# A change to a kernel

A Trainium2 kernel in raw Bass. Each change is traced through the code before it is run; then its result is given, and at the end why.

## The inputs

From the reference program:

~~~python
kernel_name = 'mk_conv_preact_d4_conv_nchw64_r2_c9aec5'
~~~

The reference program's inputs, by name, type and shape:

~~~text
x: float32 [4, 32, 96, 96]
L0_conv_w_qkv: float32 [96, 32]
L0_conv_rel_h: float32 [1, 14, 1, 4]
L0_conv_rel_w: float32 [1, 1, 14, 4]
L1_conv_W_ih: float32 [512, 32]
L1_conv_W_hh: float32 [512, 128]
L1_conv_b_ih: float32 [512]
L1_conv_b_hh: float32 [512]
L1_conv_W_lin: float32 [32, 128]
L1_conv_b_lin: float32 [32]
L2_conv_p_w: float32 [18, 32, 3, 3]
L2_conv_p_b: float32 [18]
L2_conv_m_w: float32 [9, 32, 3, 3]
L2_conv_m_b: float32 [9]
L2_conv_conv_w: float32 [32, 32, 3, 3]
L3_conv_M: float32 [8, 8]
~~~

## The kernel

This version passes the check below. Parts that the changes do not touch are left out, as marked.

~~~python
import itertools
from contextlib import ExitStack
import concourse.bass as bass
from concourse import mybir
F32 = mybir.dt.float32
BF16 = mybir.dt.bfloat16
I32 = mybir.dt.int32
U32 = mybir.dt.uint32
ALU = mybir.AluOpType
ACT = mybir.ActivationFunctionType
AX = mybir.AxisListType
P = 128
B, C, H, W = 4, 32, 96, 96
J = 4
R = H // J
HALO = 3
XR = R + 2 * HALO
GN_EPS = 1e-5
BLOCK = 8
WIN = BLOCK + 2 * HALO
HEADS = 4
D = C // HEADS
NB = 6
KEYS = WIN * WIN
HKEYS = KEYS // 2
HWIN = WIN // 2
QS = BLOCK * BLOCK
SCOLS = NB * BLOCK + 2 * HALO
NTERM = 6
ROWS = NTERM * 2 * D
NT = R // BLOCK
# ... lines 32 to 38 stand in the diff
HID = 128
CHUNKS = ((0, 8), (8, 24), (24, 48), (48, 96))
CHUNK = max(b - a for a, b in CHUNKS)
LIN = 8
GATE_OF = (1, 2, 0, 3)
BOTH_GATE_OF = (2, 0, 1, 3)
WARM = 4
HIST = 16
NTAP = 9
PADW = W + 2
NOFF = 2 * NTAP
NOUT = NOFF + NTAP
BLK = 32
NCOL = W // BLK
TROWS = R + 2
TABLE = TROWS * PADW * J
MROWS = 8
CH = MROWS * NCOL
OFFSET_ROWS = ((4, 8, 8, 4), (8, 8, 8), (8, 8, 8), (8, 8, 8))
CHUNK_OF = [(p, sum(rows[:m]), rows[m]) for p, rows in enumerate(OFFSET_ROWS) for m in range(len(rows))]
CHUNKS_UPTO = [sum(len(rows) for rows in OFFSET_ROWS[:p]) for p in range(B + 1)]
UNITS = R * NCOL
UNIT_AT = [(n, u) for n, (_, _, rows) in enumerate(CHUNK_OF) for u in range(rows * NCOL)]
GUNITS = NCOL
NGRP = UNITS // GUNITS
GN = GUNITS * BLK
ADDS = 2
NADD = NGRP // ADDS
SLOTS2 = 4
RING = 6
TURNS = [(r, r + 1) for r in range(1, R + 2, 2)] + [(0,)]
# ... lines 70 to 75 left out
FIRST = 4
# ... lines 77 to 107 left out
def due_parts():
    stages = [(6 + 3 * NU + W + prep_points(0), 0)]
    for p in range(1, B):
        stages += [(6 + 3 * NU, ATTENDED[p]), (W, STEPPED[p]), (prep_points(p), PREPARED[p])]
    stages += [(NT + 1, SHARED[0]), (NT + 1, SHARED[1]), (REST[0], SHARED[1] + REST[0]), (NT + 1, SHARED[2]),
               (REST[1] - FLUSH, B * UNITS), (FLUSH, B * UNITS)]
# ... lines 114 to 120 left out
def convolution_points(due):
    convolve_at, add_at = [], []
    for k in range(B * NGRP):
        at = first_point(due, GUNITS * (k + 1)) + 2
        if k % ADDS == 0 and k:
            at = max(at, add_at[-1] + 1)
        convolve_at.append(at)
        if k % ADDS == ADDS - 1:
            add_at.append(at + 2)
# ... lines 130 to 140 left out
def network(nc, x_in, l0, l1, l2, l3, out):
# ... lines 142 to 145 left out
    tables = [nc.dram_tensor(f"sample_table{p}", [TABLE, 4 * C], F32, kind="Internal").ap() for p in range(B)]
    k_parts = nc.dram_tensor("k_parts", [2, P, NTERM, NB * KEYS], BF16, kind="Internal").ap()
    q_parts = nc.dram_tensor("q_parts", [2, P, NTERM, NB * 2 * QS], BF16, kind="Internal").ap()
    x_parts = nc.dram_tensor("x_parts", [P, 3, W, R], BF16, kind="Internal").ap()
    ctx = ExitStack()
    with ctx:
        def sb(name, shape, dt=F32, where=ctx):
            return where.enter_context(nc.sbuf_tensor(name, shape, dt))
        def sem(name):
            return ctx.enter_context(nc.semaphore(name))
        x = sb("x", [P, B, XR, W])
# ... lines 157 to 167 left out
        blin = sb("blin", [P, 1])
        wout = sb("wout", [P, NTAP, J * C])
# ... lines 170 to 181 left out
        conv_stats = sb("conv_stats", [P, B, 6 * NADD])
        index = sb("index", [P, SLOTS2, CH, NTAP], I32)
        weight = sb("weight", [P, SLOTS2, CH, NTAP, 4])
        got = sb("got", [P, RING, NTAP, 4 * C])
        red = sb("red", [P, NTAP, 2 * C])
        samp = sb("samp", [P, NTAP, C])
        turned = sb("turned", [P, 2, NTAP, GN])
        scratch = weight[:, :, :, :, :].rearrange("p m u n q -> p (m u n q)")
# ... lines 190 to 195 left out
        with ExitStack() as a0:
# ... lines 197 to 204 left out
            v = sb("v", [HKEYS, 2, NB * 2, J, HEADS, D + 1], where=a0)
            pt = sb("pt", [HKEYS, PSLOTS, 2, 2, 2 * QS], where=a0)
# ... lines 207 to 210 left out
        with ExitStack() as a1:
            xs = sb("xs", [P, J, W, R], BF16, where=a1)
            xn = sb("xn", [P, CHUNK, R], where=a1)
            part = sb("part", [P, 3, CHUNK, R], BF16, where=a1)
# ... lines 215 to 218 left out
            hist = sb("hist", [HID, HIST, W], where=a1)
            ones = sb("ones", [96, 2 * W], BF16, where=a1)
            whh = sb("whh", [HID, 4 * HID], where=a1)
            wlin = sb("wlin", [HID, C], where=a1)
        with ExitStack() as a2:
            near = sb("near", [P, TROWS + 1, PADW + 1], where=a2)
            tab = sb("tab", [PADW, TROWS, J, 4 * C], where=a2)
            base = sb("base", [P, UNITS, NOFF], where=a2)
            cw = sb("cw", [P, NTAP, J * BLK], where=a2)
            ot = sb("ot", [P, CH * BLK], where=a2)
            raw = sb("raw", [P, CH, BLK], where=a2)
            pos = sb("pos", [P, CH, NOFF], where=a2)
            posi = sb("posi", [P, CH, NOFF], I32, where=a2)
            flo = sb("flo", [P, CH, NOFF], where=a2)
            gt = sb("gt", [P, CH, NOFF], where=a2)
            frac = sb("frac", [P, CH, NOFF], where=a2)
            rest = sb("rest", [P, CH, NOFF], where=a2)
            mask = sb("mask", [P, CH, NTAP], where=a2)
            mx0 = sb("mx0", [P, CH, NTAP], where=a2)
            mx1 = sb("mx1", [P, CH, NTAP], where=a2)
        with ExitStack() as a3:
            xr = sb("xr", [P, 2, NPAIR, P], where=a3)
            xt = sb("xt", [P, 2, NPAIR, P], where=a3)
        bank0 = ctx.enter_context(nc.psum_tensor("bank0", [P, 512], F32))
        gates_all = ctx.enter_context(nc.psum_tensor("gates", [P, 2048], F32))
        last = [ctx.enter_context(nc.psum_tensor(f"bank{i}", [P, 512], F32)) for i in range(5, 8)]
        bank = [bank0[:, :]] + [gates_all[:, 512 * i:512 * (i + 1)] for i in range(4)] + [b[:, :] for b in last]
        out_ps = [bank[0][:, ADDS * GN * i:ADDS * GN * (i + 1)] for i in range(2)]
        mean_ps = bank[0][:, 2 * ADDS * GN:2 * ADDS * GN + 1]
        var_ps = bank[0][:, 2 * ADDS * GN + 1:2 * ADDS * GN + 2]
        s_ps = bank[1:3]
        st_ps = bank[3:6]
        pv_ps = bank[6]
        misc_ps = bank[7]
# ... lines 253 to 261 stand in the diff
        quart_in = sem("quart_in")
        consts_in = sem("consts_in")
        later_in = sem("later_in")
        temps_in = sem("temps_in")
        pool_step = sem("pool_step")
        weights_ready = sem("weights_ready")
        fills_set = sem("fills_set")
        pool_passed = sem("pool_passed")
        pv_zero = sem("pv_zero")
        stats_done = sem("stats_done")
        gn_aggr = sem("gn_aggr")
        gn_mean = sem("gn_mean")
        gn_step = sem("gn_step")
        gn_dev = sem("gn_dev")
        gn_var = sem("gn_var")
        gn_std = sem("gn_std")
        gn_ready = sem("gn_ready")
        edges_zero = sem("edges_zero")
        pads_mean = sem("pads_mean")
        ones_set = sem("ones_set")
        ones_in = sem("ones_in")
        strip_ready = sem("strip_ready")
        win_ready = sem("win_ready")
        misc_done = sem("misc_done")
        k32_ready = sem("k32_ready")
        k_cast = sem("k_cast")
# ... lines 288 to 301 left out
        exp_done = sem("exp_done")
# ... lines 303 to 320 left out
        o_done = sem("o_done")
        if_done = sem("if_done")
        if_act = sem("if_act")
        f_act = sem("f_act")
        g_act = sem("g_act")
        i_act = sem("i_act")
        o_act = sem("o_act")
        prods_done = sem("prods_done")
        cell_done = sem("cell_done")
        tanh_done = sem("tanh_done")
        hid_done = sem("hid_done")
        lin_done = sem("lin_done")
        lin_added = sem("lin_added")
        halo_in = sem("halo_in")
        base_in = sem("base_in")
        taps_in = sem("taps_in")
        near_pads = sem("near_pads")
        near_ready = sem("near_ready")
        tab_turned = sem("tab_turned")
        tab_low = sem("tab_low")
        tab_high = sem("tab_high")
        tab_stored = sem("tab_stored")
        off_done = sem("off_done")
        off_out = sem("off_out")
        raw_done = sem("raw_done")
        mask_done = sem("mask_done")
# ... lines 347 to 352 stand in the diff
        samp_turned = sem("samp_turned")
        convolved = sem("convolved")
        rows_added = sem("rows_added")
        row_normed = sem("row_normed")
        row_turned = sem("row_turned")
        turned_out = sem("turned_out")
        row_multiplied = sem("row_multiplied")
        row_added = sem("row_added")
        out_stored = sem("out_stored")
        MATH = 21
        FIRST_CONSTS = 7
        LATER_CONSTS = 7
        TEMPS = 6
        def wait(eng, s, value):
            if value > 0:
                eng.wait_ge(s, value)
        def windows_of(strip_rows):
            (part, parts), (row, rows), (col, _) = strip_rows.ap
            return bass.AP(strip_rows.tensor, strip_rows.offset, [[part, parts], [BLOCK * col, NB], [row, rows], [col, WIN]])
        def image(p):
            return x[:, p, HALO:HALO + R, :]
        block = ctx.enter_context(nc.Block())
        @block.sync
        def _(sp):
            def load_x(p):
                for i in range(3):
                    rows = slice((0, 11, 19)[i], (11, 19, XR)[i])
                    sp.dma_start(x[:, p, rows, :], x_in[p, :, rows, :]).then_inc(x_loaded[p][i], 16)
            def store_k(p, G, i):
# ... lines 382 to 384 left out
                sp.dma_start(k_parts[G % 2, :, terms, :],
                             kp[:, i].rearrange("p b n -> p (b n)").unsqueeze(1).to_broadcast(
# ... lines 387 to 392 left out
            def stacks_free(p, G):
                for j in range(KR):
                    wait(sp, stacked[j], 32 * (NG * p + G - 1))
            def load_stack(p, U):
                G, j = U // J, U % J
                sp.wait_ge(parts_stored[G % 2], 16 * STORES * (NG // 2 * p + G // 2 + 1))
                wait(sp, st_done, NB * (NU * p + U - KR + 1))
# ... lines 400 to 407 left out
            def attention(p):
                wait(sp, tab_stored, 16 * len(TSTORES) * p)
# ... lines 410 to 434 left out
            def sequence_parts(p):
                sp.wait_ge(x_added, 2 * NG * (p + 1))
                for dst, src in ((whh[:, :], w_hh), (wlin[:, :], w_lin)):
# ... lines 438 to 446 left out
            def prepare(p):
                sp.wait_ge(lin_added, W // LIN * (p + 1))
                wait(sp, tab_stored, 16 * len(TSTORES) * p)
                sp.dma_start(base[:, :, :].rearrange("p u n -> p (u n)"), pix_base).then_inc(base_in, 16)
                sp.dma_start(cw[:, :, :].rearrange("p t o -> p (t o)"), conv_w).then_inc(taps_in, 16)
                sp.dma_start(x[C:P, p, HALO - 1, :], x[0:P - C, p, HALO + R - 1, :]).then_inc(halo_in, 16)
                sp.dma_start(x[0:P - C, p, HALO + R, :], x[C:P, p, HALO, :]).then_inc(halo_in, 16)
# ... lines 454 to 465 left out
            for dst, src in ((hrows[:, :, :, :, :].rearrange("p b k s c -> p (b k s c)"), head_rows),
                             (blin[:, :], b_lin), (wout[:, :, :].rearrange("p t o -> p (t o)"), out_w), (obias[:, :], out_bias)):
# ... lines 468 to 470 left out
            for p in range(1, B):
                load_x(p)
            for p in range(B):
# ... lines 474 to 476 left out
            for p in range(B):
                store_rows(p)
            sp.wait_ge(out_stored, 16 * NT * B)
        @block.gpsimd
        def _(pool):
# ... lines 482 to 508 left out
            for p in range(B):
                pool.wait_ge(tab_stored, 16 * len(TSTORES) * (p + 1))
                for u in range(UNITS):
                    uu = UNITS * p + u
                    chunk, i = UNIT_AT[uu]
                    if i == 0:
                        pool.wait_ge(index_ready, chunk + 1)
                    wait(pool, reduced, uu - RING + 1)
                    pool.sem_inc(pool_passed, 1)
                    for n in range(NTAP):
                        at = index[:, chunk % SLOTS2, i, n:n + 1].bitcast(U32)
                        pool.indirect_dma_start(
                            out=got[:, uu % RING, n, :], out_offset=None, in_=tables[p],
                            in_offset=bass.IndirectOffsetOnAxis(ap=at, axis=0)).then_inc(gathered[uu % RING], 16)
        @block.scalar
        def _(act):
# ... lines 525 to 537 left out
            def attention(p):
# ... lines 539 to 546 left out
                def read_q(G):
                    GG = NG * p + G
                    act.wait_ge(misc_done, NM * p + MISC_NUMBER["q", G, 0] + 1)
                    wait(act, q_split, GG)
# ... lines 551 to 554 left out
                def cast_q(G, i):
                    GG = NG * p + G
                    if i == 0:
                        wait(act, parts_stored[(GG - 1) % 2], 16 * STORES * ((GG - 1) // 2 + 1))
                        act.wait_ge(q32_ready, 2 * GG + 2)
                    else:
                        act.wait_ge(q_rest, GG + 1)
                    act.activation(qp[:, i], q32[:, :, :, :], ACT.Copy).then_inc(q_cast, 1)
                def cast_k(G, i):
                    GG = NG * p + G
                    if i == 0:
                        wait(act, parts_stored[(GG - 1) % 2], 16 * STORES * ((GG - 1) // 2 + 1))
                        act.wait_ge(k32_ready, 2 * GG + 2)
                    else:
                        act.wait_ge(k_rest, GG + 1)
                    act.activation(kp[:, i], k32[:, :, :], ACT.Copy).then_inc(k_cast, 1)
                def read_v(G, i):
                    act.wait_ge(misc_done, NM * p + MISC_NUMBER["v", G, i] + 1)
                    if NG * p + G >= 2:
                        act.wait_ge(pv_done, NB * (NU * p + J * (G - 1)))
                    act.activation(v[:, G % 2, 4 * i:4 * i + 4, :, :, 0:D].rearrange("p t b h d -> p t (b h) d"),
                                   misc_ps[0:HKEYS, :].rearrange("p (t m d) -> p t m d", t=4, d=D), ACT.Copy).then_inc(v_ready, 1)
                def read_o(G, i):
                    GG = NG * p + G
                    act.wait_ge(misc_done, NM * p + MISC_NUMBER["o", G, i] + 1)
                    wait(act, x_added, 2 * (GG - 1) + i + 1)
                    rows = last_ps[i] if G == NG - 1 else misc_ps
                    act.activation(sums_in[:, i].rearrange("p k n -> p (k n)"), rows[:, 0:NB * QS], ACT.Copy).then_inc(sums_in_done, 1)
                def exps(U, blk):
# ... lines 584 to 590 stand in the diff
                    act.wait_ge(consts_in, 16 * 6)
                act.activation(v[:, :, :, :, :, D:D + 1].rearrange("p l t b h d -> p (l t b h) d"),
                               ident[0:HKEYS, 0:1].unsqueeze(1).to_broadcast([HKEYS, 2 * NB * 2 * J * HEADS, 1]), ACT.Copy,
                               scale=0.0, bias=1.0).then_inc(ones_set, 1)
                windows(0)
                cast_k(0, 0)
                read_q(0)
                cast_q(0, 0)
                cast_k(0, 1)
                cast_q(0, 1)
                for i in range(3):
                    read_v(0, i)
                cast_k(1, 0)
                read_q(1)
                cast_q(1, 0)
                cast_k(1, 1)
                cast_q(1, 1)
                for U in range(NU):
                    G, b = U // J, U % J
                    for s in range(3):
                        exps(U, 2 * s)
                        exps(U, 2 * s + 1)
                        use = last_use(G, b, s)
                        if use and use[0] == "q":
                            read_q(use[1])
                        if use and use[0] == "o":
# ... lines 617 to 632 left out
            def lstm(p):
# ... lines 634 to 647 left out
                for t in range(W):
# ... lines 649 to 669 left out
                    for k, at in ((2, 2), (3, 10)):
                        if t in (at, at + 2):
                            cast_part(k, (t - at) // 2)
            def prepare(p):
# ... lines 674 to 685 left out
                def offsets(n):
                    wait(act, raw_done, n)
                    cols = CHUNK_OF[n][2] * NCOL * BLK // 2
                    for half in range(2):
                        act.wait_ge(off_done, 2 * n + half + 1)
                        act.activation(ot[:, cols * half:cols * (half + 1)], off_ps[half][:, 0:cols], ACT.Identity,
                                       bias=obias[:, 0:1]).then_inc(off_out, 1)
                def masks(n):
                    N = CHUNK_OF[n][2] * NCOL
                    act.wait_ge(raw_done, n + 1)
                    wait(act, chain, MATH * n)
# ... lines 697 to 699 left out
                wait(act, tab_stored, 16 * len(TSTORES) * p)
                for a in range(1, R, 8):
                    near_rows(a, a + 8)
                for i in range(len(TURNS)):
                    if i == 4:
                        act.wait_ge(halo_in, 32 * (p + 1))
                        near_rows(R + 1, R + 3)
# ... lines 707 to 711 left out
            def transform(p):
                def normed(r):
                    n = NT * p + r
                    wait(act, row_turned, n - 1)
# ... lines 716 to 718 left out
                def evacuate(r):
                    n = NT * p + r
                    act.wait_ge(row_turned, n + 1)
                    wait(act, row_multiplied, n - 1)
# ... lines 723 to 726 left out
                act.wait_ge(tab_stored, 16 * len(TSTORES) * B)
# ... lines 728 to 731 left out
            for p in range(B):
# ... lines 733 to 735 left out
            for p in range(B):
                transform(p)
        @block.vector
        def _(dve):
# ... lines 740 to 743 left out
            adds_done = 0
            def combine(p, kind, records):
                nonlocal gn_count
                i = gn_count
                par = p % 2
                dve.wait_ge(stats_done, records_made)
                of = conv_stats[:, p, 0:6 * records] if kind == 3 else stats[:, par, kind, 0:6 * records]
                dve.bn_aggr(mv[:, :], of).then_inc(gn_aggr, 1)
                dve.wait_ge(gn_mean, i + 1)
                dve.tensor_copy(mean[:, par, kind:kind + 1], mean_ps).then_inc(gn_step, 1)
                dve.wait_ge(gn_step, 3 * i + 1)
                dve.tensor_tensor(dev[:, :], mv[:, 0:1], mean[:, par, kind:kind + 1], ALU.subtract).then_inc(gn_step, 1)
                dve.wait_ge(gn_step, 3 * i + 2)
                dve.scalar_tensor_tensor(out=var[:, :], in0=dev[:, :], scalar=dev[:, 0:1], in1=mv[:, 1:2],
                                         op0=ALU.mult, op1=ALU.add).then_inc(gn_dev, 1)
                dve.wait_ge(gn_std, i + 1)
                dve.reciprocal(rstd[:, par, kind:kind + 1], std[:, :]).then_inc(gn_step, 1)
                dve.wait_ge(gn_step, 3 * i + 3)
                dve.scalar_tensor_tensor(out=shift[:, par, kind:kind + 1], in0=mean[:, par, kind:kind + 1], scalar=-1.0,
                                         in1=rstd[:, par, kind:kind + 1], op0=ALU.mult, op1=ALU.mult).then_inc(gn_ready, 1)
                gn_count += 1
                dve.wait_ge(gn_ready, gn_count)
            def record(p, kind, k, pixels):
                nonlocal records_made
                to = conv_stats[:, p, 6 * k:6 * k + 6] if kind == 3 else stats[:, p % 2, kind, 6 * k:6 * k + 6]
                dve.bn_stats(to, pixels).then_inc(stats_done, 1)
# ... lines 770 to 778 stand in the diff
                dve.wait_ge(weighted, uu + 1)
                dve.tensor_tensor(red[:, :, :], got[:, slot, :, 0:2 * C], got[:, slot, :, 2 * C:4 * C], ALU.add).then_inc(reduced, 1)
            def turn(uu):
                k, i = uu // GUNITS, uu % GUNITS
                dve.wait_ge(reduced, uu + 1)
                wait(dve, samp_turned, uu)
                dve.tensor_tensor(samp[:, :, :], red[:, :, 0:C], red[:, :, C:2 * C], ALU.add).then_inc(summed, 1)
                dve.wait_ge(summed, uu + 1)
                if i == 0:
                    wait(dve, convolved, k - 1)
                dve.transpose(turned[:, k % 2, :, BLK * i:BLK * (i + 1)], samp[:, :, :]).then_inc(samp_turned, 1)
            def add_rows(n):
                p, k = n // NADD, n % NADD
                dve.wait_ge(convolved, ADDS * (n + 1))
                rows = image(p)[:, ADDS * k:ADDS * (k + 1), :].rearrange("p h w -> p (h w)")
                dve.tensor_tensor(rows, out_ps[n % 2], rows, ALU.add).then_inc(rows_added, 1)
                dve.wait_ge(rows_added, n + 1)
                record(p, 3, k, rows)
            def point():
                nonlocal point_count, parts_done, adds_done
                i = point_count
                point_count += 1
                while parts_done < DUE[i]:
                    if parts_done % PARTS == 0:
                        weigh(parts_done // PARTS)
                    elif parts_done % PARTS == 1:
# ... lines 805 to 808 left out
                while adds_done < B * NADD and ADD_AT[adds_done] <= i:
# ... lines 810 to 814 left out
            def attention(p):
# ... lines 816 to 827 left out
                def read_k(G, i):
                    GG = NG * p + G
                    dve.wait_ge(misc_done, NM * p + MISC_NUMBER["k", G, i] + 1)
                    if i == 0:
                        wait(dve, k_split, GG)
                    half = slice(HKEYS * i, HKEYS * (i + 1))
                    dve.tensor_tensor(k32[:, :, half].rearrange("p b (i j) -> p b i j", j=WIN),
                                      windows_of(misc_ps[:, 0:HWIN * SCOLS].rearrange("p (i j) -> p i j", j=SCOLS)),
                                      relb[:, half].rearrange("p (i j) -> p i j", j=WIN).unsqueeze(1).to_broadcast([P, NB, HWIN, WIN]),
# ... lines 837 to 895 left out
                wait(dve, tab_stored, 16 * len(TSTORES) * p)
# ... lines 897 to 905 left out
                dve.tensor_scalar(x[P - C:P, p, HALO + R:XR, :], x[P - C:P, p, HALO + R:XR, :], 0.0, mean[P - C:P, p % 2, 0:1],
# ... lines 907 to 960 left out
                                rest_k(G + 2)
                            if (b, s) == (3, 2):
                                split_k(G + 2)
                        point()
                    read_sums(U)
                    if b == 0 and G + 3 < NG:
                        load_strip(G + 3)
                for i in range(2):
                    add_attention(NG - 1, i)
            def lstm(p):
                def columns(k):
                    first, last = CHUNKS[k]
                    n = len(CHUNKS) * p + k
                    if k >= 1:
                        dve.wait_ge(parts_out, 16 * n)
                    dve.tensor_scalar(xn[:, 0:last - first], image(p).rearrange("p f t -> p t f")[:, first:last, :],
                                      mean[:, p % 2, 1:2], rstd[:, p % 2, 1:2], ALU.subtract, ALU.mult).then_inc(y_ready, 1)
                def rest_part(k):
                    T = CHUNKS[k][1] - CHUNKS[k][0]
                    dve.wait_ge(part_cast, 2 * (len(CHUNKS) * p + k) + 1)
                    dve.tensor_tensor(xn[:, 0:T], xn[:, 0:T], part[:, 0, 0:T], ALU.subtract).then_inc(y_rest, 1)
                def last_part(k):
                    T = CHUNKS[k][1] - CHUNKS[k][0]
                    dve.wait_ge(part_cast, 2 * (len(CHUNKS) * p + k) + 2)
                    dve.tensor_tensor(part[:, 2, 0:T], xn[:, 0:T], part[:, 1, 0:T], ALU.subtract).then_inc(part_ready, 1)
                def add_linear(g):
# ... lines 987 to 993 stand in the diff
                        k = g // 2
                        record(p, 2, k, image(p)[:, :, 2 * LIN * k:2 * LIN * (k + 1)])
                combine(p, 1, 6)
                dve.memset(ones[:, :], 1.0).then_inc(bias_ones, 1)
                dve.memset(gc[:, 1, :], 0.0).then_inc(cell_zero, 1)
                for k in range(2):
                    columns(k)
                    rest_part(k)
                    last_part(k)
                dve.wait_ge(cell_zero, p + 1)
                if p == 0:
                    dve.wait_ge(later_in, 16 * 4)
                for t in range(W):
                    tt = W * p + t
                    if p == 0:
                        dve.wait_ge(f_act, tt + 1)
                        dve.tensor_tensor(prod[:, 1, :], sig[:, 0, :], gc[:, 1, :], ALU.mult).then_inc(prods_done, 1)
                        dve.wait_ge(g_act, tt + 1)
                        dve.wait_ge(i_act, tt + 1)
                        dve.tensor_tensor(prod[:, 0, :], sig[:, 1, :], gc[:, 0, :], ALU.mult).then_inc(prods_done, 1)
                        dve.wait_ge(prods_done, 2 * (tt + 1))
                    else:
                        dve.wait_ge(if_act, tt - W + 1)
                        dve.tensor_tensor(prod[:, :, :].rearrange("p k n -> p (k n)"), sig[:, 0:2].rearrange("p k n -> p (k n)"),
                                          gc[:, :, :].rearrange("p k n -> p (k n)"), ALU.mult).then_inc(prods_done, 1)
                        dve.wait_ge(prods_done, W + tt + 1)
# ... lines 1020 to 1022 left out
                    dve.tensor_tensor(hist[:, t % HIST, :], sig[:, 2, :], tcell[:, :], ALU.mult).then_inc(hid_done, 1)
                    if t % LIN == 2 and t > LIN:
                        add_linear(t // LIN - 1)
                    for k, at in ((2, 1), (3, 9)):
                        if t == at:
                            columns(k)
                        if t == at + 2:
                            rest_part(k)
                        if t == at + 4:
                            last_part(k)
                    point()
                add_linear(W // LIN - 1)
            def prepare(p):
# ... lines 1036 to 1047 left out
                dve.tensor_scalar(x[P - C:P, p, HALO + R:HALO + R + 2, :], x[P - C:P, p, HALO + R:HALO + R + 2, :], 0.0,
# ... lines 1049 to 1051 left out
                wait(dve, tab_stored, 16 * len(TSTORES) * p)
# ... lines 1053 to 1061 left out
            def pixel_math(n):
                p, first, N = CHUNK_OF[n][0], NCOL * CHUNK_OF[n][1], NCOL * CHUNK_OF[n][2]
                k = n * MATH
                assert n < SLOTS2 or parts_done // PARTS >= sum(NCOL * rows for _, _, rows in CHUNK_OF[:n - SLOTS2 + 1])
# ... lines 1066 to 1070 left out
                rows, cols = flo[:, 0:N, 0:NTAP], flo[:, 0:N, NTAP:NOFF]
                part_of = gt[:, 0:N, 0:NTAP]
                flat = gt[:, 0:N, NTAP:NOFF]
# ... lines 1074 to 1076 left out
                wait(dve, mask_done, n)
# ... lines 1078 to 1087 left out
                then(dve.tensor_scalar(part_of, rows, float(R), None, ALU.is_ge))
                for j in range(2, J):
                    then(dve.scalar_tensor_tensor(out=part_of, in0=rows, scalar=float(R * j), in1=part_of, op0=ALU.is_ge, op1=ALU.add))
                then(dve.scalar_tensor_tensor(out=flat, in0=cols, scalar=float(TROWS), in1=rows, op0=ALU.mult, op1=ALU.add))
                then(dve.tensor_scalar(flat, flat, float(J), None, ALU.mult))
                dve.scalar_tensor_tensor(out=index[:, n % SLOTS2, 0:N], in0=part_of, scalar=float(1 - R * J), in1=flat,
                                         op0=ALU.mult, op1=ALU.add).then_inc(index_ready, 1)
                dve.wait_ge(mask_done, n + 1)
                then(dve.tensor_tensor(mx0[:, 0:N, :], mask[:, 0:N, :], rest[:, 0:N, 0:NTAP], ALU.mult))
                then(dve.tensor_tensor(mx1[:, 0:N, :], mask[:, 0:N, :], frac[:, 0:N, 0:NTAP], ALU.mult))
                for q, (mxq, fy) in enumerate(((mx0, rest), (mx0, frac), (mx1, rest), (mx1, frac))):
                    dve.tensor_tensor(weight[:, n % SLOTS2, 0:N, :, q], mxq[:, 0:N, :], fy[:, 0:N, NTAP:NOFF], ALU.mult).then_inc(chain, 1)
# ... lines 1100 to 1103 left out
            def transform(p):
# ... lines 1105 to 1113 left out
                for r in range(NT):
                    add(r)
                    if p < B - 1:
                        point()
                if p < B - 1:
                    point()
            for p in range(B):
# ... lines 1121 to 1130 left out
        def _(pe):
# ... lines 1132 to 1142 left out
            def convolve(k):
                n = k // ADDS
                pe.wait_ge(samp_turned, GUNITS * (k + 1))
                if k % ADDS == 0:
                    wait(pe, rows_added, n)
                at = GN * (k % ADDS)
                for tap in range(NTAP):
                    mm = pe.matmul(out_ps[n % 2][:, at:at + GN], wout[:, tap, :], turned[:, k % 2, tap, :], start=(tap == 0), stop=(tap == NTAP - 1))
                mm.then_inc(convolved, 1)
            def point():
# ... lines 1153 to 1155 left out
                while groups_done < B * NGRP and CONVOLVE_AT[groups_done] <= i:
# ... lines 1157 to 1161 left out
            def attention(p):
                def misc_free(n):
                    if n == 0:
                        wait(pe, sums_in_done, 2 * NG * p)
# ... lines 1166 to 1177 left out
                def out_rows(to, i, columns):
                    N = BLOCK * NB * BLOCK // 2
                    for k in range(2):
                        for slot in range(2):
                            for j in columns:
                                mm = pe.matmul(to[C * j:C * (j + 1), N * k:N * (k + 1)], hrows[:, i, k, slot, :],
                                               osb[:, j, :].rearrange("p (t s q) -> p s t q", s=2, q=QS)[:, slot],
                                               start=(slot == 0), stop=(slot == 1))
                    return mm
                def project(kind, G, i):
                    GG = NG * p + G
                    misc_free(MISC_NUMBER[kind, G, i])
                    if kind == "v":
                        pe.wait_ge(win_ready, GG + 1)
                        for t in range(4):
                            blk, chunk = (4 * i + t) // 2, t % 2
                            mm = pe.matmul(misc_ps[0:HKEYS, P * t:P * (t + 1)], xwin[:, blk, HKEYS * chunk:HKEYS * (chunk + 1)],
                                           wv[:, :], start=True, stop=True)
                    elif kind == "o":
# ... lines 1197 to 1199 left out
                        mm = out_rows(misc_ps, i, range(J))
                    elif kind == "k":
                        pe.wait_ge(strip_ready, GG + 1)
                        mm = pe.matmul(misc_ps[:, 0:HWIN * SCOLS], wk[:, :], strip[:, G % 2, HWIN * i:HWIN * (i + 1), :], start=True, stop=True)
                    else:
                        pe.wait_ge(strip_ready, GG + 1)
                        mm = pe.matmul(misc_ps[:, 0:NB * QS], wq[:, :], strip[:, G % 2, HALO:HALO + BLOCK, HALO:HALO + NB * BLOCK],
                                       start=True, stop=True)
                    mm.then_inc(misc_done, 1)
                def maxima(U):
                    misc_free(MISC_NUMBER["max", U, 0])
                    pe.wait_ge(s_read, NB * (NU * p + U + 1))
                    pe.transpose(misc_ps[0:2 * NB, 0:P], mx[:, U % 2].rearrange("p a k -> p (a k)"), ident[:, :]).then_inc(misc_done, 1)
                def fill(U, j):
                    UU = NU * p + U
                    if j == 0:
                        pe.wait_ge(stacked[U % KR], 32 * (UU // KR + 1))
                    f = NB * UU + j
                    wait(pe, s_read, f - 1)
                    for k in range(2):
                        blk = 2 * (j % 3) + k
                        mm = pe.matmul(s_ps[j % 2][:, KEYS * k:KEYS * (k + 1)],
                                       qst[0:ROWS, U % KR, j // 3, blk].rearrange("p s q -> p (s q)"),
                                       kst[0:ROWS, U % KR, j // 3, blk, :], start=True, stop=True)
                    mm.then_inc(s_filled, 1)
                def turned_scores(U, blk):
                    UU = NU * p + U
# ... lines 1227 to 1237 stand in the diff
                def sums(U, s):
                    UU = NU * p + U
                    G, j = U // J, U % J
                    n = NB * UU + 2 * s
                    if s == 0:
                        pe.wait_ge(v_ready, 3 * (NG * p + G) + 3)
                        wait(pe, pv_read, UU)
                    pe.wait_ge(exp_done, n + 2)
                    for chunk in range(2):
                        for k in range(2):
                            for pair in range(2):
                                at = C * (2 * k + pair)
                                mm = pe.matmul(pv_ps[at:at + 2 * (D + 1), 2 * QS * s:2 * QS * (s + 1)],
                                               v[:, G % 2, 2 * (2 * s + k) + chunk, j, 2 * pair:2 * pair + 2, :].rearrange("p h d -> p (h d)"),
                                               pt[:, (n + k) % PSLOTS, pair, chunk, :], start=(chunk == 0), stop=(chunk == 1))
                            if chunk == 1:
                                mm.then_inc(pv_done, 1)
                point()
                combine()
                if p == 0:
                    pe.wait_ge(consts_in, 16 * 6)
                pe.wait_ge(edges_zero, 2 * (p + 1))
                for G in range(2):
                    for i in range(2):
                        project("k", G, i)
                    if G == 1:
# ... lines 1264 to 1310 left out
            def lstm(p):
                def both_inputs(first):
# ... lines 1313 to 1315 left out
                    wait(pe, o_act, W * p + first)
                    xin = xs[:, :, first:first + 2, :].rearrange("p j t f -> p t j f")
                    for n, g in enumerate(BOTH_GATE_OF):
# ... lines 1319 to 1321 left out
                        mm = pe.matmul(gate[n], bw[0:96, w], ones[0:96, :], start=False, stop=(first == 0), skip_group_check=True)
                        if first == 0 and n != 1:
                            mm.then_inc((g_done, None, if_done, o_done)[n], 1)
                def both_recurrence(t):
                    pe.wait_ge(hid_done, W * p + t)
                    h = W * (t % 2)
                    for n, g in enumerate(BOTH_GATE_OF):
                        mm = pe.matmul(gate[n][:, h:h + W], whh[:, HID * g:HID * (g + 1)], hist[:, (t - 1) % HIST, :], start=False, stop=True,
                                       skip_group_check=True)
                        if n != 1:
                            mm.then_inc((g_done, None, if_done, o_done)[n], 1)
                def inputs(first, last, gates):
# ... lines 1334 to 1337 left out
                    for n in gates:
                        w = slice(HID * GATE_OF[n], HID * (GATE_OF[n] + 1))
                        at = W * ((first + n // 2) % 2)
                        pre = gate[n][:, at:at + W * (last - first)]
                        pe.matmul(pre, wa[:, w], xin, start=True, stop=False, skip_group_check=True)
                        pe.matmul(pre, wb[:, w], xin, start=False, stop=False, skip_group_check=True)
                        mm = pe.matmul(pre, bw[0:96, w], ones[0:96, 0:W * (last - first)], start=False, stop=(first == 0), skip_group_check=True)
                        if first == 0:
                            mm.then_inc((f_done, g_done, i_done, o_done)[n], 1)
                def inputs_ahead(t):
                    if t + 1 == W:
                        return
                    if t % 2 == 1:
                        pe.wait_ge(g_act, W * p + t + 1)
                        inputs(t + 1, t + 3, (0, 1))
                    else:
                        pe.wait_ge(o_act, W * p + t + 1)
                        inputs(t + 1, min(t + 3, W), (2, 3))
                def recurrence(t):
                    pe.wait_ge(hid_done, W * p + t)
                    for n in range(4):
                        h = W * ((t + n // 2) % 2)
                        pe.matmul(gate[n][:, h:h + W], whh[:, HID * GATE_OF[n]:HID * (GATE_OF[n] + 1)], hist[:, (t - 1) % HIST, :],
                                  start=False, stop=True, skip_group_check=True).then_inc((f_done, g_done, i_done, o_done)[n], 1)
                def keep_warm():
                    for i in range(WARM):
                        pe.matmul(warm_ps, wa[:, HID * (i % 4):HID * (i % 4 + 1)], xs[:, :, 0:2, :].rearrange("p j t f -> p t j f"),
                                  start=True, stop=True)
                def linear(g):
# ... lines 1367 to 1373 stand in the diff
                    pe.wait_ge(weights_ready, 1)
                    pe.wait_ge(later_in, 16 * 4)
                pe.wait_ge(bias_ones, p + 1)
                pe.wait_ge(steps_in, 32 * (p + 1))
                if p == 0:
                    inputs(0, 2, (0, 1))
                    inputs(0, 1, (2, 3))
                else:
                    both_inputs(0)
                for t in range(W):
                    if p == 0:
                        if t > 0:
                            recurrence(t)
                        if t < W - 1:
                            keep_warm()
                        inputs_ahead(t)
                    else:
                        if t > 0:
                            both_recurrence(t)
                        if t % 2 == 1 and t + 1 < W:
                            both_inputs(t + 1)
                    if t % LIN == 0 and t > 0:
                        linear(t // LIN - 1)
                    elif p == 0 and t < W - 1:
                        keep_warm()
                    point()
                pe.wait_ge(hid_done, W * (p + 1))
                linear(W // LIN - 1)
            def prepare(p):
                def turn(i):
# ... lines 1404 to 1407 left out
                    for n, r in enumerate(TURNS[i]):
                        dst = turn_ps[i % 4][0:PADW, 2 * P * n:2 * P * (n + 1)].rearrange("p (j s c) -> p s j c", j=J, c=C)
                        for s in range(2):
                            mm = pe.transpose(dst[:, s], near[:, r, s:s + PADW], ident[:, :])
                    mm.then_inc(tab_turned, 1)
                def offsets(n):
# ... lines 1414 to 1416 left out
                    for half in range(2):
                        wait(pe, off_out, 2 * (n - 1) + half + 1)
                        for tap in range(NTAP):
                            top = first + rows // 2 * half + tap // 3
                            mm = pe.matmul(off_ps[half][:, 0:rows // 2 * W], cw[:, tap, :],
                                           near[:, top:top + rows // 2, tap % 3:tap % 3 + W], start=(tap == 0), stop=(tap == NTAP - 1))
                        mm.then_inc(off_done, 1)
# ... lines 1424 to 1434 left out
            def transform(p):
                def turn(r):
                    n = NT * p + r
                    pe.wait_ge(row_normed, n + 1)
                    wait(pe, turned_out, 2 * n)
                    for c in range(NPAIR):
                        i = c // FIRST
                        mm = pe.transpose(t_ps[i][:, P * (c - FIRST * i):P * (c - FIRST * i + 1)], xr[:, r % 2, c, :], ident[:, :])
                    mm.then_inc(row_turned, 1)
                def multiply(r):
                    n = NT * p + r
                    pe.wait_ge(turned_out, 2 * n + 2)
                    wait(pe, row_added, 2 * n)
                    for c in range(NPAIR):
                        i = c // FIRST
                        mm = pe.matmul(o_ps[i][:, P * (c - FIRST * i):P * (c - FIRST * i + 1)], xt[:, r % 2, c, :], kron[:, :],
                                       start=True, stop=True)
                    mm.then_inc(row_multiplied, 1)
                combine()
                turn(0)
                for r in range(NT):
# ... lines 1456 to 1458 left out
                    if p < B - 1:
                        point()
                if p < B - 1:
# ... lines 1462 to 1464 left out
            for p in range(B):
# ... lines 1466 to 1474 left out
def kernel(**inputs):
# ... lines 1476 to 1516 left out
    conv_w = np.zeros((C, NTAP, BLK), np.float32)
    conv_w[:, :, 0:NOUT] = np.concatenate([a["L2_conv_p_w"], a["L2_conv_m_w"]]).transpose(1, 2, 3, 0).reshape(C, NTAP, NOUT)
    bias = np.zeros((J, BLK), np.float32)
    bias[:, 0:NOUT] = np.concatenate([a["L2_conv_p_b"], a["L2_conv_m_b"]])
    tap = np.arange(NTAP)
    base = np.zeros((P, R, NCOL, 2, NTAP), np.float32)
    base[:, :, :, 0, :] = 1 + (R * (p // BLK))[:, None, None, None] + np.arange(R)[:, None, None] + (tap // 3 - 1)
    base[:, :, :, 1, :] = 1 + (p % BLK)[:, None, None, None] + BLK * np.arange(NCOL)[:, None] + (tap % 3 - 1)
    out_w = a["L2_conv_conv_w"].transpose(1, 2, 3, 0).reshape(C, NTAP, C)
# ... lines 1526 to 1534 left out
    x_in = put("x_in", np.stack([padded[:, :, R * j:R * j + XR] for j in range(J)], axis=1).reshape(B, P, XR, W))
    out = nc.dram_tensor("out", [B, P, R, W], F32, kind="ExternalOutput").ap()
    network(nc, x_in, l0, l1, l2, l3, out)
    result = run_bass_kernel_spmd(nc, [arrays], core_ids=[0])
    return result.results[0]["out"].reshape(B, J, C, R, W).transpose(0, 2, 1, 3, 4).reshape(B, C, H, W)
~~~

## The check

Each version is built for the chip and then run in the instruction-level simulator with its race detector on. The run must end, and the outputs must be finite and agree with the reference within bounds. A version can fail by a data race, a semaphore race, a deadlock, NaN or inf, wrong values, a read of memory that it has not written, or a refusal by the build. The simulator fills memory that was never written with NaN and refuses most reads of bytes that still belong to an earlier tile.

## Change 1, to the kernel above

~~~diff
--- before.py
+++ after.py
@@ -32,7 +32,7 @@
 NG = 2 * NT
 NU = NG * J
 KR = 4
-SLOTS = 3
+SLOTS = (3, 2, 2, 2)
 PSLOTS = 4
 K_TERMS = (slice(0, 3), slice(3, 5), slice(5, 6))
 STORES = 6
@@ -253,9 +253,10 @@
         last_ps = (bank[7], bank[1])
         gate = [bank[1 + n][:, 0:2 * W] for n in range(4)]
         warm_ps = bank[7][:, 0:2 * W]
-        lin_ps = bank[5][:, 0:LIN * R]
+        weight_ps = bank[5][:, 0:GUNITS * NTAP * 4]
+        lin_ps = [bank[5 if p == 0 else 7][:, 0:LIN * R] for p in range(B)]
         turn_ps = bank[1:5]
-        off_ps = bank[5:7]
+        off_ps = bank[6:8]
         t_ps = bank[1:3]
         o_ps = bank[3:5]
         x_loaded = [[sem(f"x_loaded{p}{i}") for i in range(3)] for p in range(B)]
@@ -347,6 +348,7 @@
         chain = sem("chain")
         index_ready = sem("index_ready")
         gathered = [sem(f"gathered{i}") for i in range(RING)]
+        weights_placed = sem("weights_placed")
         weighted = sem("weighted")
         reduced = sem("reduced")
         summed = sem("summed")
@@ -584,7 +586,7 @@
                     n = NB * (NU * p + U) + blk
                     act.wait_ge(st_done, n + 1)
                     wait(act, pv_done, n - PSLOTS + 1)
-                    act.activation(pt[:, n % PSLOTS].rearrange("p a c n -> p (a c n)"), st_ps[n % SLOTS][0:HKEYS, :],
+                    act.activation(pt[:, n % PSLOTS].rearrange("p a c n -> p (a c n)"), st_ps[n % SLOTS[p]][0:HKEYS, :],
                                    ACT.Exp).then_inc(exp_done, 1)
                 normalise()
                 if p == 0:
@@ -770,9 +772,15 @@
                 records_made += 1
             def weigh(uu):
                 slot, (chunk, at) = uu % RING, UNIT_AT[uu]
+                if uu % GUNITS == 0:
+                    wait(dve, weighted, uu)
+                    dve.tensor_copy(weight_ps, weight[:, chunk % SLOTS2, at:at + GUNITS].rearrange("p u n k -> p (u n k)")).then_inc(
+                        weights_placed, 1)
                 dve.wait_ge(gathered[slot], 16 * NTAP * (uu // RING + 1))
+                dve.wait_ge(weights_placed, uu // GUNITS + 1)
                 corners = got[:, slot, :, :].rearrange("p n (k c) -> p (n k) c", c=C)
-                w = weight[:, chunk % SLOTS2, at].rearrange("p n k -> p (n k)").unsqueeze(2).to_broadcast([P, NTAP * 4, C])
+                col = NTAP * 4 * (uu % GUNITS)
+                w = weight_ps[:, col:col + NTAP * 4].unsqueeze(2).to_broadcast([P, NTAP * 4, C])
                 dve.tensor_tensor(corners, corners, w, ALU.mult).then_inc(weighted, 1)
             def halve(uu):
                 slot = uu % RING
@@ -987,7 +995,7 @@
                     n = W // LIN * p + g
                     dve.wait_ge(lin_done, n + 1)
                     cols = image(p)[:, :, LIN * g:LIN * (g + 1)]
-                    dve.scalar_tensor_tensor(out=cols, in0=lin_ps.rearrange("p (t f) -> p f t", f=R), scalar=blin[:, 0:1],
+                    dve.scalar_tensor_tensor(out=cols, in0=lin_ps[p].rearrange("p (t f) -> p f t", f=R), scalar=blin[:, 0:1],
                                              in1=cols, op0=ALU.add, op1=ALU.add).then_inc(lin_added, 1)
                     if g % 2 == 1:
                         dve.wait_ge(lin_added, n + 1)
@@ -1227,11 +1235,11 @@
                     n = NB * UU + blk
                     if blk == 0:
                         pe.wait_ge(m_placed[U % KR], 32 * (UU // KR + 1))
-                    wait(pe, exp_done, n - SLOTS + 1)
+                    wait(pe, exp_done, n - SLOTS[p] + 1)
                     for pair in range(2):
                         for chunk in range(2):
                             at = P * (2 * pair + chunk)
-                            mm = pe.matmul(st_ps[n % SLOTS][0:HKEYS, at:at + P],
+                            mm = pe.matmul(st_ps[n % SLOTS[p]][0:HKEYS, at:at + P],
                                            kst[0:ROWS + 2, U % KR, pair, blk, HKEYS * chunk:HKEYS * (chunk + 1)],
                                            qst[0:ROWS + 2, U % KR, pair, blk].rearrange("p s q -> p (s q)"), start=True, stop=True)
                     mm.then_inc(st_done, 1)
@@ -1367,7 +1375,7 @@
                     wait(pe, lin_added, W // LIN * p + g)
                     at = LIN * g % HIST
                     for j in range(J):
-                        mm = pe.matmul(lin_ps[C * j:C * (j + 1), :], wlin[:, :], hist[:, at:at + LIN, R * j:R * (j + 1)], start=True, stop=True)
+                        mm = pe.matmul(lin_ps[p][C * j:C * (j + 1), :], wlin[:, :], hist[:, at:at + LIN, R * j:R * (j + 1)], start=True, stop=True)
                     mm.then_inc(lin_done, 1)
                 combine()
                 if p == 0:
~~~

### Trace

1. The diff, in order.
 - `SLOTS` becomes a per-image tuple `(3, 2, 2, 2)`.
 - `weight_ps` is new: bank 5, columns 0 to 107 (3·9·4).
 - `lin_ps` becomes a list: bank 5 for p=0, bank 7 for p≥1, 192 columns.
 - `off_ps` moves from banks 5,6 to banks 6,7.
 - `weights_placed` is a new semaphore.
 - `exps` and `turned_scores` index `st_ps` (banks 3 to 5) by `SLOTS[p]`.
 - `weigh` gains a `tensor_copy` of three units' weights into bank 5; the multiply reads them there.
 - `add_linear` and `linear` use `lin_ps[p]`.

2. Shapes. `weight` is `[P, SLOTS2, CH, NTAP, 4]`, so `weight[:, slot, at:at + 3]` flattens to 108 contiguous fp32, matching `weight_ps`: 432 bytes, inside a 2 KiB bank. Chunks hold 12 or 24 units, UNITS is 72, all multiples of 3. Unit 0 gives at=0, unit 9 gives at=9, unit 12 gives chunk 1 at=0. A group never straddles a chunk. `col` is 0, 36, 72; the last slice ends at 108.

3. Operand rules. The copy writes fp32 to PSUM from VectorE, which is allowed. The multiply has `corners` in SBUF and `w` in PSUM. The Trainium skill, on PSUM, allows a VectorE instruction one tensor input from PSUM, and here there is exactly one.

4. Can the copy overwrite weights still being read? At uu=3, `wait(dve, weighted, uu)` demands 3, reached once units 0, 1 and 2 are multiplied. At uu=285 it demands 285. The multiply waits `weights_placed >= uu // 3 + 1`: 1 for units 0 to 2, 2 for 3 to 5, 96 for the last group. One increment per group on the same queue, always issued before the wait, so neither a hang nor an ambiguous count.

5. The copy sits ahead of the `gathered` wait. Does it lose its ordering after the weight writes? For units 0 to 5 `gathered` never supplied that: the gather waits on `index_ready`, incremented before the weight products. The writes are in `pixel_math` of `prepare(p)`, and `due_parts` puts image p's units after it. Between, for every group but the first, stand `combine`'s waits, such as `dve.wait_ge(gn_aggr...)`-style chains on later VectorE results: `dve.wait_ge(gn_step, 3 * i + 1)` is the printed one. VectorE is strict FIFO and those waits follow completed later instructions. Lines 1100 to 1103, closing `pixel_math`, are left out. The reverse hazard, chunk n+4 overwriting the slot, is bounded by the assert on `parts_done`, and each copy is waited by its own multiply.

6. Bank 5 occupancy. During p=0: `st_ps[2]`, then `lin_ps[0]`. The first stage in `due_parts` has target 0 through `prepare(0)`, so the first copy comes in `attention(1)` or later. Earlier accesses: ScalarE's exps feed `x_added` before the LSTM; the matmuls of `linear(11)` are waited by `lin_done`; the read is VectorE's own `add_linear`, followed by `dve.wait_ge(lin_added, n + 1)` for odd g=11. From then on `off_ps` is off bank 5, `st_ps` uses only 3 and 4, gates use 1 to 4, `turn_ps` 1 to 4, `t_ps`/`o_ps` 1 to 4, `lin_ps[1..3]` 7. No printed TensorE or ScalarE access meets bank 5.

7. Score slots at the image change. NU=24, so p=1 begins at n=144. 144%2=0 gives bank 3 with `exp_done >= 143`; 145 gives bank 4 with `>= 144`; 146 gives bank 3 with `>= 145`, meaning exp 144 is finished. ScalarE picks the same bank through `SLOTS[p]`. p=2 starts at 288 and p=3 at 432, both even. The reuse is covered.

8. Does losing a slot make a wait cycle? For even n, turned score n now needs exp n-2, which needs `pv_done >= n - 5`, so the sums of pair n-6. With three slots, turned score n+1 already needed exp n-2. If the two scores of a pair are issued together, the demand on the pair is unchanged, including ScalarE's reads between pairs. `sums` needs exps n and n+1, whose scores both fit two slots. The issue loop is in lines 1264 to 1310, left out, so this remains the main uncertainty.

9. Bank 7 as `lin_ps` for p≥1. Prior reader: `read_o` on `last_ps[0]` or `misc_ps`, counted in `sums_in_done`; `add_attention` follows, its statistics feed `combine(p, 1, 6)`, and the LSTM matmuls start after that. `keep_warm` writes bank 7 only for p=0. `linear` waits `lin_added` before each rewrite and `add_linear` waits `lin_done`. Ordered.

10. Bank 7 as `off_ps[1]`. Before it, the last `lin_ps[p]` read must be over: `offsets` reads `near`, normalised from group statistics recorded after the last `lin_added`. The old layout had the identical pair, `lin_ps` and `off_ps[0]`, on bank 5, and this dependency is what closes it. Half 0 and half 1 each wait `off_out` before rewriting.

11. After `prepare(p)`, is `project("k", 0, 0)` in `attention(p+1)` ordered after ScalarE's last read of bank 7? `misc_free(0)` waits only `sums_in_done`, which says nothing of it. But `project` waits `strip_ready` and attention waits `edges_zero >= 2 * (p + 1)`. If VectorE produces those in its attention, they come after `pixel_math` of the last chunk, whose inputs derive from `ot`, made by ScalarE with `off_out`. The producing lines are left out, though `raw_done` gating the `ot` rewrite fits that chain.

12. Bank 6 now takes half 0 instead of half 1: same 384 columns, same 128 rows, so the rows that `sums` leaves unwritten stay written and finite.

13. Weighing. Every printed access is ordered, and values are unchanged since the copy is fp32 to fp32. The riskiest new access is the bank 5 copy beside PE and ScalarE work, closed by `SLOTS[p]` being 2 for p≥1 and `off_ps = bank[6:8]`. Residual risk lies in the hidden score order and the bank 7 handover. The forecast is a pass.

Verdict before the run: it passes the check (chance of passing: 84 in 100).

### Result

The version passed the check. It also gave the right result on a Trainium2 chip.

## Why change 1 passed

A near version failed with a data race:

~~~text
PsumBankConflict: PSUM bank conflict (core 0): PE WRITE(bank0) and the earlier DVE WRITE(bank0) both use PSUM bank 0, partitions 0-31, and nothing orders them: the earlier instruction is DVE instruction #921 and engine PE is only synchronized with DVE instructions through #917.
Prior Instruction I-18018 : DVE TensorCopy wait:S[weighted]>=3 out=[dt.float32@bank0_set+388:[[512, 128], [1, 108]]] in=[dt.float32@weight_set+108:[[3456, 128], [1, 108]]]  update:S[weights_placed]++1
[cut]
~~~

From that version to this one:

~~~diff
--- before.py
+++ after.py
@@ -33,5 +33,5 @@
 NU = NG * J
 KR = 4
-SLOTS = 3
+SLOTS = (3, 2, 2, 2)
 PSLOTS = 4
 K_TERMS = (slice(0, 3), slice(3, 5), slice(5, 6))
@@ -247,5 +247,4 @@
         mean_ps = bank[0][:, 2 * ADDS * GN:2 * ADDS * GN + 1]
         var_ps = bank[0][:, 2 * ADDS * GN + 1:2 * ADDS * GN + 2]
-        weight_ps = bank[0][:, 388:388 + GUNITS * NTAP * 4]
         s_ps = bank[1:3]
         st_ps = bank[3:6]
@@ -255,7 +254,8 @@
         gate = [bank[1 + n][:, 0:2 * W] for n in range(4)]
         warm_ps = bank[7][:, 0:2 * W]
-        lin_ps = bank[5][:, 0:LIN * R]
+        weight_ps = bank[5][:, 0:GUNITS * NTAP * 4]
+        lin_ps = [bank[5 if p == 0 else 7][:, 0:LIN * R] for p in range(B)]
         turn_ps = bank[1:5]
-        off_ps = bank[5:7]
+        off_ps = bank[6:8]
         t_ps = bank[1:3]
         o_ps = bank[3:5]
@@ -587,5 +587,5 @@
                     act.wait_ge(st_done, n + 1)
                     wait(act, pv_done, n - PSLOTS + 1)
-                    act.activation(pt[:, n % PSLOTS].rearrange("p a c n -> p (a c n)"), st_ps[n % SLOTS][0:HKEYS, :],
+                    act.activation(pt[:, n % PSLOTS].rearrange("p a c n -> p (a c n)"), st_ps[n % SLOTS[p]][0:HKEYS, :],
                                    ACT.Exp).then_inc(exp_done, 1)
                 normalise()
@@ -996,5 +996,5 @@
                     dve.wait_ge(lin_done, n + 1)
                     cols = image(p)[:, :, LIN * g:LIN * (g + 1)]
-                    dve.scalar_tensor_tensor(out=cols, in0=lin_ps.rearrange("p (t f) -> p f t", f=R), scalar=blin[:, 0:1],
+                    dve.scalar_tensor_tensor(out=cols, in0=lin_ps[p].rearrange("p (t f) -> p f t", f=R), scalar=blin[:, 0:1],
                                              in1=cols, op0=ALU.add, op1=ALU.add).then_inc(lin_added, 1)
                     if g % 2 == 1:
@@ -1236,9 +1236,9 @@
                     if blk == 0:
                         pe.wait_ge(m_placed[U % KR], 32 * (UU // KR + 1))
-                    wait(pe, exp_done, n - SLOTS + 1)
+                    wait(pe, exp_done, n - SLOTS[p] + 1)
                     for pair in range(2):
                         for chunk in range(2):
                             at = P * (2 * pair + chunk)
-                            mm = pe.matmul(st_ps[n % SLOTS][0:HKEYS, at:at + P],
+                            mm = pe.matmul(st_ps[n % SLOTS[p]][0:HKEYS, at:at + P],
                                            kst[0:ROWS + 2, U % KR, pair, blk, HKEYS * chunk:HKEYS * (chunk + 1)],
                                            qst[0:ROWS + 2, U % KR, pair, blk].rearrange("p s q -> p (s q)"), start=True, stop=True)
@@ -1376,5 +1376,5 @@
                     at = LIN * g % HIST
                     for j in range(J):
-                        mm = pe.matmul(lin_ps[C * j:C * (j + 1), :], wlin[:, :], hist[:, at:at + LIN, R * j:R * (j + 1)], start=True, stop=True)
+                        mm = pe.matmul(lin_ps[p][C * j:C * (j + 1), :], wlin[:, :], hist[:, at:at + LIN, R * j:R * (j + 1)], start=True, stop=True)
                     mm.then_inc(lin_done, 1)
                 combine()
~~~

What could most easily break is the new VectorE copy into PSUM bank 5, since TensorE and ScalarE have no wait on `weights_placed`. It holds because neither uses that bank once weighing begins. `SLOTS = (3, 2, 2, 2)` keeps later scores in banks 3 and 4, `bank[5 if p == 0 else 7]` moves the later linear outputs away, and `off_ps = bank[6:8]` moves the offsets. `due_parts` asks for 0 units through image 0's preparation. Image 0's last bank 5 matmuls are met by `dve.wait_ge(lin_done, n + 1)`, and its last read is VectorE's own.

The near version placed the weights at `bank[0][:, 388:...]`, columns 388 to 495. `out_ps` fills 0 to 383, and `mean_ps` and `var_ps` are 384 and 385, so no byte overlapped. The message still reports PE and DVE writes in bank 0, partitions 0-31, with PE synchronized only through #917 and the copy at #921. The PE write is likely a `convolve` matmul or a statistics matmul; the part of the message shown does not say which. `samp_turned` orders the turned data, not a later weights copy.

The deciding rule, given by the message and the Trainium skill's PSUM page, is that two engines must be ordered per bank and quadrant, even at disjoint columns.

The trace in hindsight. The forecast was right. Step 6 decided it, by listing every user of bank 5 after the first copy. Step 8 is false in "the demand on the pair is unchanged": with three slots score n+1 waited for `exp_done` n-1, with two it waits for n, so exp n-1 is also needed. Its `pv_done` need, n-4, still falls in the pair n-6, n-5. Step 5 is false in "`dve.wait_ge(gn_aggr...)`-style": the printed VectorE waits in `combine` are on `stats_done`, `gn_mean`, `gn_step`, `gn_std` and `gn_ready`; VectorE increments `gn_aggr`. Steps 5, 8 and 11 rested on left-out lines. The pass settles the doubts of steps 8 and 11 for the simulator, and the right chip result agrees.

To carry over. When a VectorE write is added to a PSUM bank, list every TensorE and ScalarE access to that whole bank over the write's lifetime, disjoint columns included. If the bank is cleared by moving other buffers, trace each moved buffer's handover and each shortened ring's waits.
